# A change to a kernel

A Trainium2 kernel in Tile for eight cores. Each change is traced through the code before it is run; then its result is given, and at the end why.

## The inputs

From the reference program:

~~~python
kernel_name = 'mk_flamingo_gated_d1_seqx_r4_59e8da'
~~~

The reference program's inputs, by name, type and shape, before any split over the cores:

~~~text
x: bfloat16 [4, 512, 512]
fside_BxS2xS2_0: bfloat16 [4, 512, 512]
ctx_1024: bfloat16 [4, 512, 256]
g_xattn: bfloat16 [1]
g_ffn: bfloat16 [1]
L0_ffn_gate_w: bfloat16 [16, 512]
L0_ffn_w_gate: bfloat16 [16, 512, 352]
L0_ffn_w_up: bfloat16 [16, 512, 352]
L0_ffn_w_down: bfloat16 [16, 352, 512]
L0_ffn_ws_gate: bfloat16 [512, 704]
L0_ffn_ws_up: bfloat16 [512, 704]
L0_ffn_ws_down: bfloat16 [704, 512]
~~~

## The kernel

This version passes the check below. Parts that the changes do not touch are left out, as marked.

~~~python
import concourse.bass as bass
from concourse import mybir
from concourse.libnrt import ArmIdentity, get_dma_mask_from_physical
F32 = mybir.dt.float32
BF = mybir.dt.bfloat16
F16 = mybir.dt.float16
I32 = mybir.dt.int32
U32 = mybir.dt.uint32
ALU = mybir.AluOpType
AF = mybir.ActivationFunctionType
AX = mybir.AxisListType
E = mybir.EngineType
GROUPS = [list(range(8))]
CORES = ("core_a", "core_b", "hbm")
PAIRS = ("core_a", "core_b")
EPS = 1e-6
LN_EPS = 1e-5
MAGIC = 1536.0
BIG = 2048.0
ROWS = 2304
MCH = [(0, 128), (128, 128), (256, 96)]
SCH = [(0, 128), (128, 128), (256, 128), (384, 128), (512, 128), (640, 64)]
def input_shard_spec():
    return {
        "x": (PAIRS, "hbm", None),
        "fside_BxS2xS2_0": (PAIRS, None, None),
        "ctx_1024": (PAIRS, None, None),
        "L0_ffn_w_gate": (CORES, None, None),
        "L0_ffn_w_up": (CORES, None, None),
        "L0_ffn_w_down": (CORES, None, None),
    }
def kernel(tc, ins, outs):
    nc = tc.nc
    V, S, G, T = nc.vector, nc.scalar, nc.gpsimd, nc.tensor
# ... lines 35 to 37 left out
    def after(ins_, *events):
        for e in events:
            tc.add_manual_dep(
                ins_.ins, e.ins.name,
                mybir.DependencyInfo(mybir.DependencyClass.Sync, mybir.DependencyReason.DATA),
                reason="load order",
            )
        return ins_
# ... lines 46 to 53 left out
    ):
        def st(shape, dt=F32, name=None, pool=None, **k):
            return (pool or sp).tile(shape, dt, name=name, **k)
        def ps(shape, dt=F32):
            return pp.tile(shape, dt, name="ps", tag="ps")
        def fl(t):
            return t[:].rearrange("p a b -> p (a b)")
        pid = nc.partition_id()
        x_sb = st([128, 2, 512], BF, "x_sb", wp)
        for j in range(2):
            nc.sync.dma_start(out=x_sb[:, j], in_=x_in[0, j * 128:(j + 1) * 128])
        w_sb = st([128, 4, 512], BF, "w_sb", wp)
        for c in range(2):
            nc.sync.dma_start(out=w_sb[:, 2 * c:2 * c + 2], in_=w_in[0, 256 * c:256 * c + 256].rearrange("(c p) d -> p c d", p=128))
        dw_sb = st([128, 4, 256], BF, "dw_sb", wp)
        gw_sb = st([16, 512], BF, "gw_sb", wp)
        nc.sync.dma_start(out=gw_sb[:], in_=ins["L0_ffn_gate_w"][:, :])
        gx_sb = st([128, 2], BF, "gx_sb", wp)
        nc.sync.dma_start(out=gx_sb[:, 0:1], in_=ins["g_xattn"][:].rearrange("(o k) -> o k", o=1).broadcast_to([128, 1]))
        nc.sync.dma_start(out=gx_sb[:, 1:2], in_=ins["g_ffn"][:].rearrange("(o k) -> o k", o=1).broadcast_to([128, 1]))
        par = pid % 2
        spp = nc.sync.partition_id()
        for o in range(2):
            at = ((spp + o) % 2) * 128
            nc.sync.dma_start(out=dw_sb[:, :, o * 128:o * 128 + 128], in_=dw_in[0].rearrange("(c p) i -> p c i", p=128)[:, :, bass.ds(at, 128)])
        xg = nc.dram_tensor("xg", [2560, 512], BF)
        wt = nc.dram_tensor("wt", [2560, 16], F16)
        yp = nc.dram_tensor("yp", [ROWS, 512], BF)
        e255d = nc.dram_tensor("e255d", [16, 512], BF)
        amx_all = st([128, 8, 8], F32, "amx_all")
        ama_all = st([128, 8, 3], F32, "ama_all")
        wq = st([128, 2, 514], F32, "wq")
        m_all = st([128, 8, 32], F16, "m_all")
        parts = [st([128, 8, 256], BF, f"parts{q}") for q in range(4)]
        fin_all = [st([128, 8, 256], BF, f"fin_all{q}") for q in range(4)]
        zero = st([128, 1024], BF, "zero", cp)
        V.memset(zero[:, 0:512], 0.0)
        lneps = st([128, 1], F32, "lneps", cp)
        V.memset(lneps[:], LN_EPS)
        warm = st([128, 1], F32, "warm", cp)
        def table(f):
            S.activation(warm[:], lneps[:], f)
        table(AF.Sqrt)
        iota_i = st([128, 128], I32, "iota_i", cp)
        G.iota(iota_i[:], pattern=[[1, 128]], base=0, channel_multiplier=0)
        col_i = st([128, 1], I32, "col_i", cp)
        G.iota(col_i[:], pattern=[[0, 1]], base=0, channel_multiplier=1)
        iota_f = st([128, 128], F32, "iota_f", cp)
        V.tensor_copy(iota_f[:], iota_i[:])
        col = st([128, 1], F32, "col", cp)
        V.tensor_copy(col[:], col_i[:])
        id32 = st([128, 128], F32, "id32", cp)
        V.tensor_scalar(out=id32[:], in0=iota_f[:], scalar1=col[:], scalar2=None, op0=ALU.is_equal)
        idb = st([128, 128], BF, "idb", cp)
        V.tensor_copy(idb[:], id32[:])
        id16 = st([128, 128], F16, "id16", cp)
        S.copy(id16[:], id32[:])
        hot = fp.tile([128, 512], F32, name="hot")
        def heat(n, cols=512):
            for _ in range(n):
                T.matmul(hot[:, 0:cols], zero[:, 0:128], zero[:, 0:cols], start=True, stop=True)
        heat(6)
        cc_ctx = tc.collective(
            replica_groups=GROUPS, sems=16,
            shared_outs=[amx_all[:], ama_all[:], wq[:], xg[:, :], wt[:, :], m_all[:], e255d[:, :]]
            + [t[:] for t in parts] + [t[:] for t in fin_all],
        )
        with cc_ctx as cc:
            sems = cc.sems
            def send(i, dst, src, **kind):
                return cc.remote_dma_broadcast_einops(dst, src, remote_sem=sems[i], **kind)
            def bcast(i, dst, src, **kind):
                inc = send(i, dst, src, **kind)
                return cc.wait_inc(sems[i], inc, acquire=[dst])
            def stats(src, j, mv):
                b6 = rp.tile([128, 6], F32, name="b6")
                V.bn_stats(out=b6[:], in_=src)
                V.bn_aggr(out=mv[:, j], in_=b6[:])
            def rowbc(colt, n, b=None, lo=0):
                b = b or ps([128, n, 128])
                for c in range(n):
                    T.transpose(b[:, lo + c], colt[:, lo + c:lo + c + 1].broadcast_to([128, 128]), id32[:])
                return b
# ... lines 137 to 158 left out
            def iota_part(i):
                G.tensor_scalar(out=iotaL[:, 32 * i:32 * i + 32], in0=iota_i[:, 32 * i:32 * i + 32].unsqueeze(2).broadcast_to([128, 32, 16]), scalar1=-BIG, scalar2=None, op0=ALU.add)
            iota_part(0)
            mv = st([128, 2, 2], F32, "mv")
            sd = st([128, 2], F32, "sd")
            rs = st([128, 2], F32, "rs")
# ... lines 165 to 168 left out
            for j in range(2):
                stats(x_sb[:, j], j, mv)
                S.activation(sd[:, j:j + 1], mv[:, j, 1:2], AF.Sqrt, bias=lneps[:])
            pT = []
            for j in range(2):
                V.reciprocal(rs[:, j:j + 1], sd[:, j:j + 1])
                V.tensor_scalar(out=xn[:, j], in0=x_sb[:, j], scalar1=mv[:, j, 0:1], scalar2=rs[:, j:j + 1], op0=ALU.subtract, op1=ALU.mult)
                p = ps([128, 4, 128])
                for c in range(4):
                    T.transpose(p[:, c], xn[:, j, c * 128:(c + 1) * 128], id32[:])
                pT.append(p)
            heat(4)
            for c in range(2):
                S.activation(aw[:, 2 * c:2 * c + 2], w_sb[:, 2 * c:2 * c + 2], AF.Abs)
            ta = st([128, 2, 512], BF, "ta")
            V.tensor_tensor(out=ta[:, 0], in0=aw[:, 0], in1=aw[:, 1], op=ALU.max)
            V.tensor_reduce(out=amx[:, 0], in_=pT[0][:], axis=AX.X, op=ALU.max, apply_absolute_value=True)
            V.tensor_reduce(out=amx[:, 1], in_=pT[1][:], axis=AX.X, op=ALU.max, apply_absolute_value=True)
            got1 = bcast(0, amx_all[:], fl(amx), repeat="R p f -> S p R f")
            G.memset(zero[:, 512:1024], 0.0)
            iota_part(1)
            iota_part(2)
            for j in range(2):
                S.activation(ax[:, j], xn[:, j], AF.Abs)
            t1w = st([128, 512], BF, "t1w")
            V.tensor_tensor(out=ta[:, 1], in0=aw[:, 2], in1=aw[:, 3], op=ALU.max)
            V.tensor_tensor(out=t1w[:], in0=ta[:, 0], in1=ta[:, 1], op=ALU.max)
            def colmax_t(t, n):
                p = ps([128, n, 128], BF)
                for c in range(n):
                    T.transpose(p[:, c], t[:, c * 128:(c + 1) * 128], idb[:])
                return p
            def colmax(p, n, name):
                m = st([128, n], F32, name + "m")
                V.tensor_reduce(out=m[:], in_=p[:], axis=AX.X, op=ALU.max, apply_absolute_value=True)
                m1 = st([128, n], F32, name + "m1")
                V.tensor_scalar(out=m1[:], in0=m[:], scalar1=EPS, scalar2=None, op0=ALU.max)
                r = st([128, n], F32, name + "r")
                V.reciprocal(r[:], m1[:])
                return r
            gwc = st([16, 512], F32, "gwc", cp)
            gsum = st([16, 1], F32, "gsum", cp)
            gmean = st([16, 1], F32, "gmean", cp)
            gwT = st([128, 4, 16], F32, "gwT", cp)
            cp_ = colmax_t(t1w, 4)
            gjunk = st([16, 512], BF, "gjunk", cp)
            S.activation(gjunk[:], gw_sb[:], AF.Copy, accum_out=gsum[:])
            pm1 = st([128, 4], F32, "pm1")
            V.tensor_reduce(out=pm1[:], in_=amx_all[:, bass.ds((pid // 2) * 2, 2)].rearrange("p r (j c) -> p c r j", c=4), axis=AX.XY, op=ALU.max)
            wr = colmax(cp_, 4, "cw")
            dwT = st([128, 2, 512], BF, "dwT")
# ... lines 220 to 226 left out
            def cd_max(o):
                V.tensor_reduce(out=cdm[:, o:o + 1], in_=dwT[:, o], axis=AX.X, op=ALU.max, apply_absolute_value=True)
# ... lines 229 to 235 left out
            def load_expert(k, got=None):
                a = st([128, 4, 352], BF, f"wg{k}", wp)
                ld = nc.sync.dma_start(out=a[:], in_=ins["L0_ffn_w_gate"][k].rearrange("(c p) i -> p c i", p=128))
                if got is not None:
                    after(ld, got)
                b = st([128, 4, 352], BF, f"wu{k}", wp)
                nc.sync.dma_start(out=b[:], in_=ins["L0_ffn_w_up"][k].rearrange("(c p) i -> p c i", p=128))
                c = st([128, 3, 512], BF, f"wd{k}", wp)
                nc.sync.dma_start(out=c[:, 0:2], in_=ins["L0_ffn_w_down"][k, 0:256].rearrange("(c p) h -> p c h", p=128))
                nc.sync.dma_start(out=c[0:96, 2], in_=ins["L0_ffn_w_down"][k, 256:352])
                wg.append(a); wu.append(b); wd.append(c)
            load_expert(0)
            def smooth(mx, n, wr, name):
                pm = mx
                q = st([128, n], F32, name + "q")
                V.scalar_tensor_tensor(out=q[:], in0=pm[:], scalar=EPS, in1=wr[:], op0=ALU.max, op1=ALU.mult)
                s = st([128, n], F32, name + "s")
                S.activation(s[:], q[:], AF.Sqrt)
                s2 = st([128, n], F32, name + "s2")
                V.tensor_scalar(out=s2[:], in0=s[:], scalar1=EPS, scalar2=None, op0=ALU.max)
                r = st([128, n], F32, name + "r")
                V.reciprocal(r[:], s2[:])
                return s2, r
# ... lines 259 to 266 left out
            def scales(rm, sc, inv):
                V.tensor_scalar(out=sc, in0=rm, scalar1=EPS, scalar2=1.0 / 127.0, op0=ALU.max, op1=ALU.mult)
                V.reciprocal(inv, sc)
            def rowmax(mag, row, acc, n):
                junk = rp.tile([128, n], BF, name=f"junk{n}")
                V.tensor_tensor_reduce(out=junk[:], in0=mag, in1=row, scale=1.0, scalar=0.0, op0=ALU.mult, op1=ALU.max, accum_out=acc)
            def quant(src, inv, nk, eng=None):
                q = rp.tile([128, nk * 128], F16, name=f"q{nk}{eng is V}")
                if eng is V:
                    V.tensor_scalar(out=q[:], in0=src, scalar1=inv, scalar2=MAGIC, op0=ALU.mult, op1=ALU.add)
                else:
                    S.activation(q[:], src, AF.Copy, scale=inv, bias=MAGIC)
                p = ps([128, nk, 128], F16)
                for k in range(nk):
                    T.transpose(p[:, k], q[:, k * 128:(k + 1) * 128], id16[:])
                return p
            def evac(eng, dst, p):
                if eng is S:
                    S.activation(dst, p[:], AF.Copy, bias=-MAGIC)
                else:
                    V.tensor_scalar(out=dst, in0=p[:], scalar1=-MAGIC, scalar2=None, op0=ALU.add)
# ... lines 288 to 301 left out
            def mine(t, i):
                return t[:, bass.ds(par + 2 * i, 1)].rearrange("p o d -> p (o d)")
            def w_max(i):
                rowmax(mine(aw, i), fl(sb), w1_(wm, i), 512)
            def x_max(j):
                rowmax(ax[:, j], fl(rb), w1_(xm, j), 512)
            def sc_(rm, sc):
                V.tensor_scalar(out=sc, in0=rm, scalar1=EPS, scalar2=1.0 / 127.0, op0=ALU.max, op1=ALU.mult)
# ... lines 310 to 331 left out
            for arm in tc.SwitchCoreId([E.Pool], n=128):
# ... lines 333 to 336 left out
                cc.remote_dma(wq[:, 1], wq[:, 0], remote_sem=sems[4], pid=to.pnc, routing_id=to.rid, dma_engine_mask=mask)
                gotp = cc.wait_inc(sems[4], bin(back).count("1"), acquire=[wq[:, 1]])
            xscb_p = rowbc(xsc, 2)
            xscb = st([128, 256], F32, "xscb")
# ... lines 341 to 368 left out
            def hid(o, i):
                V.scalar_tensor_tensor(out=hs[:, o, i], in0=hp[o, i][:], scalar=w1_(scales_of(o), i), in1=xscb[:], op0=ALU.mult, op1=ALU.mult)
                if i == 0:
                    S.activation(sg[:, o], hs[:, o, 0], AF.Silu)
            def unit(o):
                V.tensor_tensor(out=aT[:, o], in0=sg[:, o], in1=hs[:, o, 1], op=ALU.mult)
            def unit_max(o):
                V.tensor_reduce(out=ama[:, o:o + 1], in_=aT[:, o], axis=AX.X, op=ALU.max, apply_absolute_value=True)
# ... lines 377 to 386 left out
            for c in range(4):
                T.transpose(pg[:, c], gwc[:, c * 128:(c + 1) * 128], id32[0:16, 0:16])
            got2 = bcast(1, ama_all[:], ama[:], repeat="R p f -> S p R f")
            xT = xs[:, 0].bitcast(BF).rearrange("p (j c q) -> p j c q", j=2, c=4)
            pxT = ps([128, 2, 4, 128], BF)
            for j in range(2):
                for c in range(4):
                    T.transpose(pxT[:, j, c], x_sb[:, j, c * 128:(c + 1) * 128], idb[:])
            table(AF.Sqrt)
            S.copy(gwT[:], pg[:])
            S.copy(xT, pxT[:])
            tmp3 = st([128, 4, 16], F32, "tmp3")
            def split3(eng, src, pieces, n):
                t = tmp3[:, 0:n]
                eng.tensor_copy(pieces[:, :, 0], src[:])
                eng.tensor_tensor(out=t, in0=src[:], in1=pieces[:, :, 0], op=ALU.subtract)
                eng.tensor_copy(pieces[:, :, 1], t)
                eng.tensor_tensor(out=pieces[:, :, 2], in0=t, in1=pieces[:, :, 1], op=ALU.subtract)
            def sum3(out_, p):
                V.tensor_reduce(out=out_[:], in_=p[:].rearrange("p a s e -> p a e s"), axis=AX.X, op=ALU.add)
            gw3 = st([128, 4, 3, 16], BF, "gw3")
            split3(G, gwT, gw3, 4)
            lgx_p = ps([128, 2, 3, 16])
            heat(11)
            fl2 = st([128, 2], F32, "fl2")
            V.scalar_tensor_tensor(out=fl2[:], in0=ama[:, 0:2], scalar=EPS, in1=dr[:], op0=ALU.max, op1=ALU.mult)
            V.tensor_scalar(out=fl2[:], in0=fl2[:], scalar1=EPS * EPS, scalar2=None, op0=ALU.max)
            load_expert(1, gotp)
            wsd = st([128, 6, 512], BF, "wsd", wp)
            after(nc.sync.dma_start(out=wsd[:, 0:5], in_=ins["L0_ffn_ws_down"][0:640].rearrange("(c p) h -> p c h", p=128)), got2)
            nc.sync.dma_start(out=wsd[0:64, 5], in_=ins["L0_ffn_ws_down"][640:704])
            nc.sync.dma_start(out=xg[1024:1280].rearrange("(p j) d -> p (j d)", j=2), in_=zero[:, 0:1024])
            nc.sync.dma_start(out=wt[1024:1280].rearrange("(p j) d -> p (j d)", j=2), in_=zero[:, 0:32].bitcast(F16))
            yz = yp[:, :].rearrange("(q p j) d -> p q (j d)", p=128, j=2)
            def zero_rows(q0, q1):
                return nc.sync.dma_start(out=yz[:, q0:q1], in_=zero[:, 0:1024].unsqueeze(1).broadcast_to([128, q1 - q0, 1024]))
            zero_rows(0, 5)
            pair = (pid // 2) * 2 + (pid + 1) % 2
            q3 = st([128, 2], F32, "q3")
            V.tensor_tensor(out=q3[:], in0=ama_all[:, bass.ds(pair, 1), 1:3].rearrange("p o c -> p (o c)"), in1=dr[:], op=ALU.mult)
            V.tensor_tensor(out=q3[:], in0=q3[:], in1=fl2[:], op=ALU.max)
            s3 = st([128, 2], F32, "s3")
            S.activation(s3[:], q3[:], AF.Sqrt)
            r3 = st([128, 2], F32, "r3")
            V.reciprocal(r3[:], s3[:])
            asT = st([128, 2, 256], F32, "asT")
            dm = st([128, 4], F32, "dm")
            am = st([128, 2], F32, "am")
            dsc = st([128, 4], F32, "dsc")
            dinv = st([128, 4], F32, "dinv")
            asc = st([128, 2], F32, "asc")
            ainv = st([128, 2], F32, "ainv")
            dst = st([128, 4], F32, "dst")
            dqT = st([128, 2, 512], BF, "dqT")
            aqT = st([128, 2, 256], BF, "aqT")
            def ds_mul(eng, o, half):
                cs = slice(256 * half, 256 * half + 256)
                if eng is S:
                    S.activation(ws[:, o, cs], dwT[:, o, cs], AF.Copy, scale=s3[:, o:o + 1])
                else:
                    V.tensor_scalar(out=ws[:, o, cs], in0=dwT[:, o, cs], scalar1=s3[:, o:o + 1], scalar2=None, op0=ALU.mult)
            def rows(src, b):
                p = ps([128, 2, 256])
                for c in range(2):
                    for o in range(2):
                        T.transpose(p[:, c, o * 128:(o + 1) * 128], src[:, o, 256 * b + c * 128:256 * b + c * 128 + 128], id32[:])
                return p
            qd = st([128, 4, 256], F16, "qd")
            qb = ws[:, 0].bitcast(BF).rearrange("p (a b) -> p a b", a=4)
            def quant_pair(p, inv, dst_, engs, ev, at=None):
                q = [rp.tile([128, 256], F16, name=f"qd{engs[c] is V}")[:] if at is None else qd[:, at + c] for c in range(2)]
# ... lines 458 to 468 left out
            def ints(c):
                V.tensor_scalar(out=qb[:, c], in0=qd[:, c], scalar1=-MAGIC, scalar2=None, op0=ALU.add)
            def row_max(p, m):
                V.tensor_reduce(out=m, in_=p[:], axis=AX.X, op=ALU.max, apply_absolute_value=True)
# ... lines 473 to 498 left out
            dscb_p = rowbc(dst, 4)
            dscb = st([128, 512], F32, "dscb")
            te0 = quant_pair(pd0, dinv[:, 0:2], dqT[:, :, 0:256], (S, S), V, 0)
            te1 = quant_pair(pd1, dinv[:, 2:4], dqT[:, :, 256:512], (S, S), V, 2)
            sc_(am[:], asc[:])
            sum3(lgx, lgx_p)
            V.reciprocal(ainv[:], asc[:])
            ints(0)
            ta_ = quant_pair(pa_, ainv, aqT[:], (S, V), V)
# ... lines 508 to 510 left out
            evac(S, dqT[:, :, 0:256], te0)
            S.copy(dscb[:], fl(dscb_p))
            gs_ = st([128, 4, 16], F32, "gs_")
            gs3 = st([128, 4, 3, 16], BF, "gs3")
            gp = ps([128, 2, 3, 16])
            gq = st([128, 2, 16], F32, "gq")
            gq3 = st([128, 2, 3, 16], BF, "gq3")
            G.tensor_tensor(out=gs_[:], in0=gwT[:], in1=dst[:].unsqueeze(2).broadcast_to([128, 4, 16]), op=ALU.mult)
            split3(G, gs_, gs3, 4)
            for k in range(2):
                for c in range(4):
                    T.matmul(gp[:, k].rearrange("p s e -> p (s e)"), qb[:, c, k * 128:(k + 1) * 128], gs3[:, c].rearrange("p s e -> p (s e)"), start=(c == 0), stop=(c == 3))
            evac(V, dqT[:, :, 256:512], te1)
            evac(V, aqT[:], ta_)
            sum3(gq, gp)
            split3(V, gq, gq3, 2)
            x1 = st([128, 2, 512], F32, "x1")
            m8 = st([128, 2, 8], F32, "m8")
            i8 = st([128, 2, 8], U32, "i8")
            mv2 = st([128, 2, 2], F32, "mv2")
            sd2 = st([128, 2], F32, "sd2")
            rs2 = st([128, 2], F32, "rs2")
            nb = st([128, 2], F32, "nb")
            nrs = st([128, 2], F32, "nrs")
            xb = st([128, 2, 512], BF, "xb")
            t1 = st([128, 2, 512], F32, "t1")
            yp_ = []
            for j in range(2):
                y = ps([128, 512])
                for k in range(2):
                    T.matmul(y[:], aqT[:, k, j * 128:(j + 1) * 128], dqT[:, k], start=(k == 0), stop=(k == 1))
                yp_.append(y)
            hiT = st([128, 4, 256], BF, "hiT")
            o12 = st([128, 2, 2, 16], F32, "o12")
            own = st([128, 2, 16], F16, "own")
            lg = st([128, 2, 16], F32, "lg")
            b6 = st([128, 6], F32, "b6x")
            S.activation(t1[:, 1], yp_[1][:], AF.Copy, scale=asc[:, 1:2])
            G.tensor_tensor(out=t1[:, 1], in0=t1[:, 1], in1=dscb[:], op=ALU.mult)
            V.scalar_tensor_tensor(out=t1[:, 0], in0=yp_[0][:], scalar=asc[:, 0:1], in1=dscb[:], op0=ALU.mult, op1=ALU.mult)
            lg2 = ps([128, 2, 3, 16])
            for j in range(2):
                for k in range(2):
                    T.matmul(lg2[:, j].rearrange("p s e -> p (s e)"), aqT[:, k, j * 128:(j + 1) * 128], gq3[:, k].rearrange("p s e -> p (s e)"), start=(k == 0), stop=(k == 1))
            heat(6)
            V.tensor_tensor(out=x1[:, 0], in0=t1[:, 0], in1=x_sb[:, 0], op=ALU.add)
            sum3(lg, lg2)
            V.bn_stats(out=b6[:], in_=x1[:, 0])
            V.scalar_tensor_tensor(out=lg[:, 0], in0=lg[:, 0], scalar=asc[:, 0:1], in1=lgx[:, 0], op0=ALU.mult, op1=ALU.add)
            V.bn_aggr(out=mv2[:, 0], in_=b6[:])
            V.scalar_tensor_tensor(out=lg[:, 1], in0=lg[:, 1], scalar=asc[:, 1:2], in1=lgx[:, 1], op0=ALU.mult, op1=ALU.add)
            for j in range(2):
                V.max(out=m8[:, j], in_=lg[:, j])
            G.tensor_tensor(out=x1[:, 1], in0=t1[:, 1], in1=x_sb[:, 1], op=ALU.add)
            heat(6)
            z = st([128, 2], F32, "z")
            e2 = st([128, 2, 2], F32, "e2")
            def gather_x(j, lo=0, hi=512):
                return send(3, xg[1280 * j:1280 * j + 1024, lo:hi].rearrange("(r p) d -> r p d", r=8), xb[:, j, lo:hi], repeat="R p f -> S R p f", local_sem=sems[14])
            S.activation(sd2[:, 0:1], mv2[:, 0, 1:2], AF.Sqrt, bias=lneps[:])
            V.reciprocal(rs2[:, 0:1], sd2[:, 0:1])
            V.tensor_scalar(out=xb[:, 0], in0=x1[:, 0], scalar1=mv2[:, 0, 0:1], scalar2=rs2[:, 0:1], op0=ALU.subtract, op1=ALU.mult)
            inc = gather_x(0, 0, 256)
            for j in range(2):
                V.max_index(out=i8[:, j], in_max=m8[:, j], in_values=lg[:, j])
            for e in range(2):
                V.tensor_tensor(out=o12[:, e], in0=iota_f[:, 0:16].unsqueeze(1).broadcast_to([128, 2, 16]), in1=i8[:, :, e:e + 1].broadcast_to([128, 2, 16]), op=ALU.is_equal)
            V.tensor_tensor(out=own[:], in0=o12[:, 0], in1=o12[:, 1], op=ALU.add)
            bcast(2, m_all[:], fl(own), repeat="R p f -> S p R f")
            inc += gather_x(0, 256, 512)
            sum1 = st([128, 2], F32, "sum1")
            nmean = st([128, 1], F32, "nmean")
            S.activation(t1[:, 1], x1[:, 1], AF.Copy, accum_out=sum1[:, 0:1])
            S.activation(nmean[:], sum1[:, 0:1], AF.Copy, scale=-1.0 / 512.0)
            S.activation(t1[:, 1], x1[:, 1], AF.Square, bias=nmean[:], accum_out=sum1[:, 1:2])
            S.activation(sd2[:, 1:2], sum1[:, 1:2], AF.Sqrt, bias=lneps[:], scale=1.0 / 512.0)
            Mk = st([128, 2, 16], F16, "Mk")
            Mkf = fl(Mk)
            cnt = st([32, 1], F16, "cnt")
            ge = st([128, 2, 16], F32, "ge")
            lo = st([128, 2, 16], F16, "lo")
            heat(5)
            R = st([128, 2, 16, 2], F16, "R")
            L = st([128, 2, 128, 16], F16, "L")
            idx = st([128, 2, 2], U32, "idx")
            row = st([128, 2, 2], U32, "row")
            spare = st([128, 2, 2], F32, "spare")
            xe = st([128, 2, 2, 512], BF, "xe")
            xw = st([128, 2, 2, 16], F16, "xw")
            table(AF.Exp)
            V.reciprocal(rs2[:, 1:2], sd2[:, 1:2])
            V.tensor_scalar(out=xb[:, 1], in0=x1[:, 1], scalar1=nmean[:], scalar2=rs2[:, 1:2], op0=ALU.add, op1=ALU.mult)
            inc += gather_x(1)
            heat(2)
            pxb = []
            for j in range(2):
                p = ps([128, 4, 128], BF)
                for c in range(4):
                    T.transpose(p[:, c], xb[:, j, c * 128:(c + 1) * 128], idb[:])
                pxb.append(p)
                heat(1)
            V.tensor_scalar(out=nrs[:], in0=rs2[:], scalar1=-1.0, scalar2=None, op0=ALU.mult)
            V.tensor_copy(Mk[:].rearrange("p k (r j) -> p k r j", j=2),
                          m_all[:].rearrange("p r (j e) -> p r j e", j=2)[:, :, :, bass.ds(pid * 2, 2)].rearrange("p r j k -> p k r j"))
            pcnt = ps([32, 1])
            T.matmul(pcnt[:], Mkf, ones[:, 0:1], start=True, stop=True)
            pos = ps([128, 2, 16])
            T.matmul(fl(pos), utri[:], Mkf, start=True, stop=False)
            T.matmul(fl(pos), nbig[:], Mkf, start=False, stop=False)
            V.tensor_tensor(out=nb[:], in0=m8[:, :, 0], in1=nrs[:], op=ALU.mult)
            V.tensor_copy(cnt[:], pcnt[:])
            T.matmul(fl(pos), cnt[:].broadcast_to([32, 128]), ut32[:], start=False, stop=True)
            heat(2)
            V.tensor_scalar(out=ge[:], in0=pos[:], scalar1=128.0 - BIG, scalar2=None, op0=ALU.is_ge)
            V.scalar_tensor_tensor(out=lo[:], in0=ge[:], scalar=-128.0, in1=pos[:], op0=ALU.mult, op1=ALU.add)
            G.tensor_tensor(out=R[:, :, :, 1], in0=vc[:].unsqueeze(1).broadcast_to([128, 2, 16]), in1=ge[:], op=ALU.mult)
            G.tensor_tensor(out=R[:, :, :, 0], in0=vc[:].unsqueeze(1).broadcast_to([128, 2, 16]), in1=R[:, :, :, 1], op=ALU.subtract)
            for j in range(2):
                hc = S.copy(hiT[:, :, j * 128:(j + 1) * 128], pxb[j][:])
                if j == 0:
                    after(zero_rows(5, 7), hc)
            for j in range(2):
                ex = rp.tile([128, 16], F32, name="ex")
                S.activation(ex[:], lg[:, j], AF.Exp, bias=nb[:, j:j + 1], scale=rs2[:, j:j + 1], accum_out=z[:, j:j + 1])
                S.activation(e2[:, j], m8[:, j, 0:2], AF.Exp, bias=nb[:, j:j + 1], scale=rs2[:, j:j + 1])
            table(AF.Silu)
            pi_ = ps([128, 2, 32, 2])
            pi = [pi_[:, k] for k in range(2)]
            def slots(k, i):
                V.tensor_tensor(out=L[:, k, :, i:i + 8], in0=iotaL[:, :, i:i + 8], in1=lo[:, k, i:i + 8].unsqueeze(1).broadcast_to([128, 128, 8]), op=ALU.is_equal)
            last_gather = [None]
            def locate(k):
                for i in range(16):
                    T.matmul(pi[k], L[:, k, :, i], R[:, k, i].unsqueeze(1).broadcast_to([128, 32, 2]), start=(i == 0), stop=(i == 15))
            def index(k):
                V.tensor_scalar(out=idx[:, k], in0=pi[k][:, 0], scalar1=1024.0, scalar2=None, op0=ALU.add)
            def rows(k):
                V.scalar_tensor_tensor(out=spare[:, k], in0=pi[k][:, 0], scalar=0.0, in1=dump[:], op0=ALU.is_equal, op1=ALU.mult)
                V.scalar_tensor_tensor(out=row[:, k], in0=pi[k][:, 0], scalar=1024.0, in1=spare[:, k], op0=ALU.add, op1=ALU.add)
            def gather(k):
                for hh in range(2):
                    last_gather[0] = G.indirect_dma_start(out=xe[:, k, hh], out_offset=None, in_=xg[:, :],
                                         in_offset=bass.IndirectOffsetOnAxis(ap=idx[:, k, hh:hh + 1], axis=0))
            aS = st([128, 6, 256], BF, "aS")
            def up_mm(wt, xT, o, n):
                p = ps([128, 256])
                for k in range(4):
                    T.matmul(p[0:n], wt[:, k, o:o + n], xT[:, k], start=(k == 0), stop=(k == 3))
                return p
            def up_act(dst, pgt, put, n):
                gs = rp.tile([128, 256], F32, name="gs")
                S.activation(gs[0:n], pgt[0:n], AF.Silu)
                V.tensor_tensor(out=dst, in0=gs[0:n], in1=put[0:n], op=ALU.mult)
            def up_piece(wt_g, wt_u, xT, dst, o, n):
                up_act(dst, up_mm(wt_g, xT, o, n), up_mm(wt_u, xT, o, n), n)
            def shared(m):
                o, n = SCH[m]
                up_piece(wsg, wsu, hiT, aS[0:n, m], o, n)
            def weigh(k):
                for hh in (1, 0):
                    G.indirect_dma_start(out=xw[:, k, hh], out_offset=None, in_=wt[:, :],
                                         in_offset=bass.IndirectOffsetOnAxis(ap=idx[:, k, hh:hh + 1], axis=0))
# ... lines 673 to 683 left out
            up_act(aS[:, 0], sg0, su0, 128)
            cc.wait_inc(sems[3], inc, acquire=[xg[:, :]])
            gather(0)
            rz = st([128, 2], F32, "rz")
            V.reciprocal(rz[:], z[:])
            ew = st([128, 2, 2], F32, "ew")
            w12 = st([128, 2, 2, 16], F32, "w12")
            wown = st([128, 2, 16], F16, "wown")
            V.tensor_tensor(out=ew[:], in0=e2[:], in1=rz[:].unsqueeze(2).broadcast_to([128, 2, 2]), op=ALU.mult)
            for e in range(2):
                V.tensor_tensor(out=w12[:, e], in0=o12[:, e], in1=ew[:, :, e:e + 1].broadcast_to([128, 2, 16]), op=ALU.mult)
            V.tensor_tensor(out=wown[:], in0=w12[:, 0], in1=w12[:, 1], op=ALU.add)
            index(1)
            incw = send(15, wt[:, :].rearrange("(j q) d -> j q d", j=2)[:, 0:1024].rearrange("j (r p) d -> r p j d", r=8), wown[:], repeat="R p j f -> S R p j f")
            gather(1)
            after(zero_rows(7, 9), last_gather[0])
            cc.wait_inc(sems[15], incw, acquire=[wt[:, :]])
            for k in range(2):
                weigh(k)
            up_act(aS[:, 1], sg1, su1, 128)
            for k in range(2):
                rows(k)
            shared(2)
            sg3 = up_mm(wsg, hiT, 384, 128)
            xeT = st([128, 2, 4, 256], BF, "xeT")
            aE = st([128, 2, 3, 256], BF, "aE")
            eo = st([128, 2, 2, 512], BF, "eo")
            e255 = st([128, 2, 512], BF, "e255")
            wsl = st([128, 2, 2], F32, "wsl")
            def turn(k, hh, eng):
                p = ps([128, 4, 128], BF)
                for c in range(4):
                    T.transpose(p[:, c], xe[:, k, hh, c * 128:(c + 1) * 128], idb[:])
                if eng is S:
                    S.copy(xeT[:, k, :, hh * 128:(hh + 1) * 128], p[:])
                else:
                    V.tensor_copy(xeT[:, k, :, hh * 128:(hh + 1) * 128], p[:])
            def slot_w(k):
                V.tensor_copy(wsl[:, k], xw[:, k, :, bass.ds(pid * 2 + k, 1)])
            def gate_up(k, m):
                o, n = MCH[m]
                up_piece(wg[k], wu[k], xeT[:, k], aE[0:n, k, m], o, n)
            def down_e(k, hh):
                p = ps([128, 512])
                for m, (o, n) in enumerate(MCH):
                    T.matmul(p[:], aE[0:n, k, m, hh * 128:(hh + 1) * 128], wd[k][0:n, m], start=(m == 0), stop=(m == 2))
                if hh:
                    S.activation(eo[:, k, 1], p[:], AF.Copy, scale=wsl[:, k, 1:2])
                else:
                    V.tensor_scalar(out=eo[:, k, 0], in0=p[:], scalar1=wsl[:, k, 0:1], scalar2=None, op0=ALU.mult)
                return p
            def scatter(k):
                prev = None
                for hh in (1, 0):
                    sc = G.indirect_dma_start(out=yp[:, :], out_offset=bass.IndirectOffsetOnAxis(ap=row[:, k, hh:hh + 1], axis=0),
                                              in_=eo[:, k, hh], in_offset=None, **({"compute_op": ALU.add} if k == 1 else {}))
                    if prev is not None:
                        tc.declare_no_dep(sc.ins, prev.ins, reason="rows of one expert are distinct")
                    prev = sc
            def half_mm(p, w, o, n, hh, x=0):
                t = slice(hh * 128, hh * 128 + 128)
                for k in range(4):
                    T.matmul(p[0:n, t], w[:, k, o:o + n], xeT[:, x, k, t], start=(k == 0), stop=(k == 3))
# ... lines 747 to 772 left out
            g2, u2, s2b = ps([128, 256]), ps([128, 256]), st([128, 256], F32, "s2b")
            def part(hh, *ms):
                for m in ms:
                    o, n = MCH[m]
                    for c in range(2):
                        T.matmul(pB[hh, c][:], aE[0:n, 1, m, hh * 128:(hh + 1) * 128], wd[1][0:n, m, c * 256:(c + 1) * 256], start=(m == 0), stop=(m == 2))
            def act2(hh):
                t = slice(hh * 128, hh * 128 + 128)
                S.activation(s2b[0:n2, t], g2[0:n2, t], AF.Silu)
            def mul2(hh):
                t = slice(hh * 128, hh * 128 + 128)
                V.tensor_tensor(out=aE[0:n2, 1, 2, t], in0=s2b[0:n2, t], in1=u2[0:n2, t], op=ALU.mult)
            def scaled(hh):
                S.activation(eo[:, 1, hh, 0:256], pB[hh, 0][:], AF.Copy, scale=wsl[:, 1, hh:hh + 1])
                V.tensor_scalar(out=eo[:, 1, hh, 256:512], in0=pB[hh, 1][:], scalar1=wsl[:, 1, hh:hh + 1], scalar2=None, op0=ALU.mult)
# ... lines 788 to 822 left out
            def exchange(q):
                j, h = quarters[q]
                return send(6 + q, parts[q][:], yp[1280 * j:1280 * j + 1024, 256 * h:256 * h + 256], rearrange="R (S p) f -> S p R f", local_sem=sems[14])
            inc6 = [exchange(q) for q in range(3)] + [None]
            cc.wait_inc(sems[5], inc5, acquire=[e255d[:, :]])
            e255s = st([16, 512], BF, "e255s")
            nc.sync.dma_start(out=e255s[:], in_=e255d[:, :])
            fin = [ps([128, 256]) for q in range(4)]
            def down(q):
                j, h = quarters[q]
                cs = slice(256 * h, 256 * h + 256)
                for m, (o, n) in enumerate(SCH):
                    T.matmul(fin[q][:], aS[0:n, m, j * 128:(j + 1) * 128], wsd[0:n, m, cs], start=(m == 0), stop=False)
            def late(q):
                j, h = quarters[q]
                T.matmul(fin[q][:], wvT[:, j], e255s[:, 256 * h:256 * h + 256], start=False, stop=False)
# ... lines 839 to 847 left out
            def combine(q):
                j, h = quarters[q]
                cc.wait_inc(sems[6 + q], inc6[q], acquire=[parts[q][:]])
                for r in range(8):
                    T.matmul(fin[q][:], idb[:], parts[q][:, r], start=False, stop=(r == 7))
                V.scalar_tensor_tensor(out=fin_all[q][:, 0], in0=fin[q][:], scalar=tg[:, 1:2], in1=x1[:, j, 256 * h:256 * h + 256], op0=ALU.mult, op1=ALU.add)
            def deliver(qs, then=None):
                for arm in tc.SwitchCoreId([E.Pool, E.SP], n=128):
                    me = arm.logical % 8
                    base = arm.logical - me
                    dst0 = ArmIdentity(phys[base], n=128).pa
                    if then is not None and not me:
                        inc6[then] = exchange(then)
                    for q in qs:
                        j, h = quarters[q]
                        if me:
                            mask = get_dma_mask_from_physical(arm.pa.phys, dst0.phys)
                            cc.remote_dma(fin_all[q][:, me], fin_all[q][:, 0], remote_sem=sems[10 + q], pid=dst0.pnc, routing_id=dst0.rid, dma_engine_mask=mask)
                        else:
                            tot = sum(bin(get_dma_mask_from_physical(ArmIdentity(phys[base + i], n=128).pa.phys, arm.pa.phys)).count("1") for i in range(1, 8))
                            cc.wait_inc(sems[10 + q], tot, acquire=[fin_all[q][:]])
                            nc.sync.dma_start(out=out[:].rearrange("b (r j p) d -> j p (b r) d", r=2, j=2)[j, :, :, 256 * h:256 * h + 256], in_=fin_all[q][:])
                    if then is not None and me:
                        inc6[then] = exchange(then)
            combine(0)
            deliver([0], then=3)
            combine(1)
            down(3)
            late(3)
            combine(2)
            combine(3)
            deliver([1, 2, 3])
            cc.wait_inc(sems[14], 7 * G.remote_dma_broadcast_local_sem_inc, acquire_for_writing=[yp[:, :], xb[:]], block_collective=True)
~~~

## The check

Each version is built for the chip and then run in the instruction-level simulator with its race detector on. The run must end, and the outputs must be finite and agree with the reference within bounds. A version can fail by a data race, a semaphore race, a deadlock, NaN or inf, wrong values, a read of memory that it has not written, or a refusal by the build. The simulator fills memory that was never written with NaN and refuses most reads of bytes that still belong to an earlier tile. Tile gives a tile its slot at its first write; tiles of one tag take their slots in the order in which the code first writes them, while other ready work may be reordered; a deadlock over slots is found when the kernel is built. The race detector takes semaphore waits and drains, with what follows from them, as order. Queue order serves between TensorE's matmuls and transposes, except in the row-tile case below; on another engine it does not order a compute instruction's write after an earlier compute instruction's read, whatever the distance. It also counts as data races, when nothing orders them, two engines on one PSUM bank and 32-partition quadrant, reads included; two matmuls from different row tiles of one tiling mode into one bank and quadrant; and two Pool instructions in which different Q7 cores both read or both write the same 16 partitions, the cores being counted from each operand's start partition. A wait on an engine's compute instruction covers its earlier compute instructions. Most reads of SBUF or PSUM bytes last written under another tensor's name are refused, padding included.

## Change 1, to the kernel above

~~~diff
--- before.py
+++ after.py
@@ -6,6 +6,7 @@
 F16 = mybir.dt.float16
 I32 = mybir.dt.int32
 U32 = mybir.dt.uint32
+U16 = mybir.dt.uint16
 ALU = mybir.AluOpType
 AF = mybir.ActivationFunctionType
 AX = mybir.AxisListType
@@ -76,7 +77,7 @@
         for o in range(2):
             at = ((spp + o) % 2) * 128
             nc.sync.dma_start(out=dw_sb[:, :, o * 128:o * 128 + 128], in_=dw_in[0].rearrange("(c p) i -> p c i", p=128)[:, :, bass.ds(at, 128)])
-        xg = nc.dram_tensor("xg", [2560, 512], BF)
+        xg = nc.dram_tensor("xg", [2560, 514], U16)
         wt = nc.dram_tensor("wt", [2560, 16], F16)
         yp = nc.dram_tensor("yp", [ROWS, 512], BF)
         e255d = nc.dram_tensor("e255d", [16, 512], BF)
@@ -86,7 +87,7 @@
         m_all = st([128, 8, 32], F16, "m_all")
         parts = [st([128, 8, 256], BF, f"parts{q}") for q in range(4)]
         fin_all = [st([128, 8, 256], BF, f"fin_all{q}") for q in range(4)]
-        zero = st([128, 1024], BF, "zero", cp)
+        zero = st([128, 1056], BF, "zero", cp)
         V.memset(zero[:, 0:512], 0.0)
         lneps = st([128, 1], F32, "lneps", cp)
         V.memset(lneps[:], LN_EPS)
@@ -185,7 +186,7 @@
             V.tensor_reduce(out=amx[:, 0], in_=pT[0][:], axis=AX.X, op=ALU.max, apply_absolute_value=True)
             V.tensor_reduce(out=amx[:, 1], in_=pT[1][:], axis=AX.X, op=ALU.max, apply_absolute_value=True)
             got1 = bcast(0, amx_all[:], fl(amx), repeat="R p f -> S p R f")
-            G.memset(zero[:, 512:1024], 0.0)
+            G.memset(zero[:, 512:1056], 0.0)
             iota_part(1)
             iota_part(2)
             for j in range(2):
@@ -415,7 +416,7 @@
             wsd = st([128, 6, 512], BF, "wsd", wp)
             after(nc.sync.dma_start(out=wsd[:, 0:5], in_=ins["L0_ffn_ws_down"][0:640].rearrange("(c p) h -> p c h", p=128)), got2)
             nc.sync.dma_start(out=wsd[0:64, 5], in_=ins["L0_ffn_ws_down"][640:704])
-            nc.sync.dma_start(out=xg[1024:1280].rearrange("(p j) d -> p (j d)", j=2), in_=zero[:, 0:1024])
+            nc.sync.dma_start(out=xg[1024:1280].rearrange("(p j) d -> p (j d)", j=2), in_=zero[:, 0:1028].bitcast(U16))
             nc.sync.dma_start(out=wt[1024:1280].rearrange("(p j) d -> p (j d)", j=2), in_=zero[:, 0:32].bitcast(F16))
             yz = yp[:, :].rearrange("(q p j) d -> p q (j d)", p=128, j=2)
             def zero_rows(q0, q1):
@@ -523,16 +524,20 @@
             evac(V, dqT[:, :, 256:512], te1)
             evac(V, aqT[:], ta_)
             sum3(gq, gp)
-            split3(V, gq, gq3, 2)
+            split3(G, gq, gq3, 2)
             x1 = st([128, 2, 512], F32, "x1")
             m8 = st([128, 2, 8], F32, "m8")
             i8 = st([128, 2, 8], U32, "i8")
-            mv2 = st([128, 2, 2], F32, "mv2")
             sd2 = st([128, 2], F32, "sd2")
-            rs2 = st([128, 2], F32, "rs2")
+            rs2 = st([128, 2, 1], F32, "rs2")
             nb = st([128, 2], F32, "nb")
             nrs = st([128, 2], F32, "nrs")
             xb = st([128, 2, 512], BF, "xb")
+            xcb = st([128, 2, 512], BF, "xcb")
+            sq = st([128, 2, 512], BF, "sq")
+            sum1 = st([128, 2], F32, "sum1")
+            mean = st([128, 2], F32, "mean")
+            var = st([128, 2], F32, "var")
             t1 = st([128, 2, 512], F32, "t1")
             yp_ = []
             for j in range(2):
@@ -544,33 +549,29 @@
             o12 = st([128, 2, 2, 16], F32, "o12")
             own = st([128, 2, 16], F16, "own")
             lg = st([128, 2, 16], F32, "lg")
-            b6 = st([128, 6], F32, "b6x")
+            z = st([128, 2], F32, "z")
+            e2 = st([128, 2, 2], F32, "e2")
+            def centered(j):
+                V.tensor_scalar(out=mean[:, j:j + 1], in0=sum1[:, j:j + 1], scalar1=1.0 / 512.0, scalar2=mv[:, j, 0:1], op0=ALU.mult, op1=ALU.add)
+                V.scalar_tensor_tensor(out=xcb[:, j], in0=t1[:, j], scalar=mean[:, j:j + 1], in1=x_sb[:, j], op0=ALU.subtract, op1=ALU.add)
+            def gather_x(j, lo=0, hi=512):
+                return send(3, xg[1280 * j:1280 * j + 1024, lo:hi].rearrange("(r p) d -> r p d", r=8), xcb[:, j, lo:hi].bitcast(U16), repeat="R p f -> S R p f", local_sem=sems[14])
+            V.scalar_tensor_tensor(out=t1[:, 0], in0=yp_[0][:], scalar=asc[:, 0:1], in1=dscb[:], op0=ALU.mult, op1=ALU.mult, accum_out=sum1[:, 0:1])
             S.activation(t1[:, 1], yp_[1][:], AF.Copy, scale=asc[:, 1:2])
-            G.tensor_tensor(out=t1[:, 1], in0=t1[:, 1], in1=dscb[:], op=ALU.mult)
-            V.scalar_tensor_tensor(out=t1[:, 0], in0=yp_[0][:], scalar=asc[:, 0:1], in1=dscb[:], op0=ALU.mult, op1=ALU.mult)
             lg2 = ps([128, 2, 3, 16])
             for j in range(2):
                 for k in range(2):
                     T.matmul(lg2[:, j].rearrange("p s e -> p (s e)"), aqT[:, k, j * 128:(j + 1) * 128], gq3[:, k].rearrange("p s e -> p (s e)"), start=(k == 0), stop=(k == 1))
             heat(6)
-            V.tensor_tensor(out=x1[:, 0], in0=t1[:, 0], in1=x_sb[:, 0], op=ALU.add)
+            centered(0)
+            inc = gather_x(0, 0, 256)
+            G.tensor_tensor(out=t1[:, 1], in0=t1[:, 1], in1=dscb[:], op=ALU.mult)
+            S.activation(sq[:, 0], xcb[:, 0], AF.Square, accum_out=var[:, 0:1])
             sum3(lg, lg2)
-            V.bn_stats(out=b6[:], in_=x1[:, 0])
-            V.scalar_tensor_tensor(out=lg[:, 0], in0=lg[:, 0], scalar=asc[:, 0:1], in1=lgx[:, 0], op0=ALU.mult, op1=ALU.add)
-            V.bn_aggr(out=mv2[:, 0], in_=b6[:])
-            V.scalar_tensor_tensor(out=lg[:, 1], in0=lg[:, 1], scalar=asc[:, 1:2], in1=lgx[:, 1], op0=ALU.mult, op1=ALU.add)
+            for j in range(2):
+                V.scalar_tensor_tensor(out=lg[:, j], in0=lg[:, j], scalar=asc[:, j:j + 1], in1=lgx[:, j], op0=ALU.mult, op1=ALU.add)
             for j in range(2):
                 V.max(out=m8[:, j], in_=lg[:, j])
-            G.tensor_tensor(out=x1[:, 1], in0=t1[:, 1], in1=x_sb[:, 1], op=ALU.add)
-            heat(6)
-            z = st([128, 2], F32, "z")
-            e2 = st([128, 2, 2], F32, "e2")
-            def gather_x(j, lo=0, hi=512):
-                return send(3, xg[1280 * j:1280 * j + 1024, lo:hi].rearrange("(r p) d -> r p d", r=8), xb[:, j, lo:hi], repeat="R p f -> S R p f", local_sem=sems[14])
-            S.activation(sd2[:, 0:1], mv2[:, 0, 1:2], AF.Sqrt, bias=lneps[:])
-            V.reciprocal(rs2[:, 0:1], sd2[:, 0:1])
-            V.tensor_scalar(out=xb[:, 0], in0=x1[:, 0], scalar1=mv2[:, 0, 0:1], scalar2=rs2[:, 0:1], op0=ALU.subtract, op1=ALU.mult)
-            inc = gather_x(0, 0, 256)
             for j in range(2):
                 V.max_index(out=i8[:, j], in_max=m8[:, j], in_values=lg[:, j])
             for e in range(2):
@@ -578,12 +579,13 @@
             V.tensor_tensor(out=own[:], in0=o12[:, 0], in1=o12[:, 1], op=ALU.add)
             bcast(2, m_all[:], fl(own), repeat="R p f -> S p R f")
             inc += gather_x(0, 256, 512)
-            sum1 = st([128, 2], F32, "sum1")
-            nmean = st([128, 1], F32, "nmean")
-            S.activation(t1[:, 1], x1[:, 1], AF.Copy, accum_out=sum1[:, 0:1])
-            S.activation(nmean[:], sum1[:, 0:1], AF.Copy, scale=-1.0 / 512.0)
-            S.activation(t1[:, 1], x1[:, 1], AF.Square, bias=nmean[:], accum_out=sum1[:, 1:2])
-            S.activation(sd2[:, 1:2], sum1[:, 1:2], AF.Sqrt, bias=lneps[:], scale=1.0 / 512.0)
+            S.activation(sq[:, 1], t1[:, 1], AF.Copy, accum_out=sum1[:, 1:2])
+            centered(1)
+            inc += gather_x(1, 0, 256)
+            S.activation(sq[:, 1], xcb[:, 1], AF.Square, accum_out=var[:, 1:2])
+            S.activation(sd2[:], var[:], AF.Sqrt, bias=lneps[:], scale=1.0 / 512.0)
+            G.tensor_tensor(out=x1[:, 0], in0=t1[:, 0], in1=x_sb[:, 0], op=ALU.add)
+            heat(6)
             Mk = st([128, 2, 16], F16, "Mk")
             Mkf = fl(Mk)
             cnt = st([32, 1], F16, "cnt")
@@ -595,44 +597,45 @@
             idx = st([128, 2, 2], U32, "idx")
             row = st([128, 2, 2], U32, "row")
             spare = st([128, 2, 2], F32, "spare")
-            xe = st([128, 2, 2, 512], BF, "xe")
+            xe = st([128, 2, 2, 514], U16, "xe")
             xw = st([128, 2, 2, 16], F16, "xw")
             table(AF.Exp)
-            V.reciprocal(rs2[:, 1:2], sd2[:, 1:2])
-            V.tensor_scalar(out=xb[:, 1], in0=x1[:, 1], scalar1=nmean[:], scalar2=rs2[:, 1:2], op0=ALU.add, op1=ALU.mult)
-            inc += gather_x(1)
-            heat(2)
-            pxb = []
-            for j in range(2):
-                p = ps([128, 4, 128], BF)
-                for c in range(4):
-                    T.transpose(p[:, c], xb[:, j, c * 128:(c + 1) * 128], idb[:])
-                pxb.append(p)
-                heat(1)
-            V.tensor_scalar(out=nrs[:], in0=rs2[:], scalar1=-1.0, scalar2=None, op0=ALU.mult)
             V.tensor_copy(Mk[:].rearrange("p k (r j) -> p k r j", j=2),
                           m_all[:].rearrange("p r (j e) -> p r j e", j=2)[:, :, :, bass.ds(pid * 2, 2)].rearrange("p r j k -> p k r j"))
+            V.reciprocal(rs2[:, :, 0], sd2[:])
+            inc += send(3, xg[:, 512:514].rearrange("(j q) d -> j q d", j=2)[:, 0:1024].rearrange("j (r p) d -> r p j d", r=8), rs2[:].bitcast(U16), repeat="R p j f -> S R p j f")
+            inc += gather_x(1, 256, 512)
             pcnt = ps([32, 1])
             T.matmul(pcnt[:], Mkf, ones[:, 0:1], start=True, stop=True)
             pos = ps([128, 2, 16])
             T.matmul(fl(pos), utri[:], Mkf, start=True, stop=False)
             T.matmul(fl(pos), nbig[:], Mkf, start=False, stop=False)
+            V.tensor_copy(cnt[:], pcnt[:])
+            for j in range(2):
+                V.tensor_scalar(out=xb[:, j], in0=xcb[:, j], scalar1=rs2[:, j], scalar2=None, op0=ALU.mult)
+            V.tensor_scalar(out=nrs[:], in0=rs2[:, :, 0], scalar1=-1.0, scalar2=None, op0=ALU.mult)
             V.tensor_tensor(out=nb[:], in0=m8[:, :, 0], in1=nrs[:], op=ALU.mult)
-            V.tensor_copy(cnt[:], pcnt[:])
             T.matmul(fl(pos), cnt[:].broadcast_to([32, 128]), ut32[:], start=False, stop=True)
+            pxb = []
+            for j in range(2):
+                p = ps([128, 4, 128], BF)
+                for c in range(4):
+                    T.transpose(p[:, c], xb[:, j, c * 128:(c + 1) * 128], idb[:])
+                pxb.append(p)
             heat(2)
             V.tensor_scalar(out=ge[:], in0=pos[:], scalar1=128.0 - BIG, scalar2=None, op0=ALU.is_ge)
             V.scalar_tensor_tensor(out=lo[:], in0=ge[:], scalar=-128.0, in1=pos[:], op0=ALU.mult, op1=ALU.add)
             G.tensor_tensor(out=R[:, :, :, 1], in0=vc[:].unsqueeze(1).broadcast_to([128, 2, 16]), in1=ge[:], op=ALU.mult)
             G.tensor_tensor(out=R[:, :, :, 0], in0=vc[:].unsqueeze(1).broadcast_to([128, 2, 16]), in1=R[:, :, :, 1], op=ALU.subtract)
+            G.tensor_tensor(out=x1[:, 1], in0=t1[:, 1], in1=x_sb[:, 1], op=ALU.add)
             for j in range(2):
                 hc = S.copy(hiT[:, :, j * 128:(j + 1) * 128], pxb[j][:])
                 if j == 0:
                     after(zero_rows(5, 7), hc)
             for j in range(2):
                 ex = rp.tile([128, 16], F32, name="ex")
-                S.activation(ex[:], lg[:, j], AF.Exp, bias=nb[:, j:j + 1], scale=rs2[:, j:j + 1], accum_out=z[:, j:j + 1])
-                S.activation(e2[:, j], m8[:, j, 0:2], AF.Exp, bias=nb[:, j:j + 1], scale=rs2[:, j:j + 1])
+                S.activation(ex[:], lg[:, j], AF.Exp, bias=nb[:, j:j + 1], scale=rs2[:, j], accum_out=z[:, j:j + 1])
+                S.activation(e2[:, j], m8[:, j, 0:2], AF.Exp, bias=nb[:, j:j + 1], scale=rs2[:, j])
             table(AF.Silu)
             pi_ = ps([128, 2, 32, 2])
             pi = [pi_[:, k] for k in range(2)]
@@ -711,9 +714,11 @@
             e255 = st([128, 2, 512], BF, "e255")
             wsl = st([128, 2, 2], F32, "wsl")
             def turn(k, hh, eng):
+                rows_ = xe[:, k, hh, 0:512].bitcast(BF)
+                V.tensor_scalar(out=rows_, in0=rows_, scalar1=xe[:, k, hh, 512:514].bitcast(F32), scalar2=None, op0=ALU.mult)
                 p = ps([128, 4, 128], BF)
                 for c in range(4):
-                    T.transpose(p[:, c], xe[:, k, hh, c * 128:(c + 1) * 128], idb[:])
+                    T.transpose(p[:, c], xe[:, k, hh, c * 128:(c + 1) * 128].bitcast(BF), idb[:])
                 if eng is S:
                     S.copy(xeT[:, k, :, hh * 128:(hh + 1) * 128], p[:])
                 else:
@@ -877,4 +882,4 @@
             combine(2)
             combine(3)
             deliver([1, 2, 3])
-            cc.wait_inc(sems[14], 7 * G.remote_dma_broadcast_local_sem_inc, acquire_for_writing=[yp[:, :], xb[:]], block_collective=True)
+            cc.wait_inc(sems[14], 8 * G.remote_dma_broadcast_local_sem_inc, acquire_for_writing=[yp[:, :], xcb[:]], block_collective=True)
~~~

### Trace

1. Hunks in order.
- `U16` is added.
- `xg` becomes [2560, 514] U16, with rows of 1028 B. `zero` grows to 1056 columns, and its second memset covers 512:1056.
- The zero fill of `xg[1024:1280]` takes `zero[:, 0:1028]`.
- `split3` for `gq3` moves to G.
- `mv2`, `b6x` and `nmean` go. `xcb`, `sq`, `mean` and `var` come, `sum1` moves up, and `rs2` becomes [128, 2, 1].
- `centered` replaces bn_stats. The gathers send `xcb`, and `accum_out` appears on a V `scalar_tensor_tensor`.
- `rs2` is sent into columns 512:514 on `sems[3]`. `xb` becomes local only.
- PSUM order is now pcnt, pos, pxb0, pxb1.
- `xe` is U16 of 514, and `turn` scales it in place.
- The final wait takes 8 increments and acquires `xcb`.

2. Fill shapes. `xg[1024:1280]` is 256 rows, and `(p j) d -> p (j d)` with j=2 gives [128, 1028]. The source `zero[:, 0:1028].bitcast(U16)` is [128, 1028]. Its bytes come from `V.memset(zero[:, 0:512])` and `G.memset(zero[:, 512:1056])`, and 1028 is below 1056. The other users stop at column 1024. An empty slot (pi = 0, idx = 1024) thus reads zeros in all 514 columns, and 0 times 0 is 0. No NaN enters there.

3. Are all columns of the gathered token rows written? For j=0, `gather_x(0, 0, 256)` and `gather_x(0, 256, 512)` cover rows 0..1023, columns 0..511. For j=1 the two sends cover rows 1280..2303. The `rs2` send views `xg[:, 512:514]` as [2, 1280, 2], keeps 0:1024, and splits to r=8, p=128, j=2, d=2. Its source `rs2[:].bitcast(U16)` is [128, 2, 2], and "R p j f" matches. For r=7, p=127, j=1 the row is 1280+1023 = 2303, the same row as the data. The zero fill's rows 1024..1279 meet none of these, so the writers are disjoint.

4. Is anything read before arrival? `inc` sums five sends: 0a, 0b, 1a, rs2, 1b. The only printed wait on `sems[3]` is `cc.wait_inc(sems[3], inc, acquire=[xg[:, :]])`, before `gather(0)`, and it asks for the full sum. No partial threshold exists that a different send could satisfy. The five sends have five returned values added, including the narrow one. The order among sends is immaterial.

5. Local counts. Sends with `local_sem=sems[14]` before the change: three gathers and four exchanges (three in the list, one through `then=3`), giving 7. Now there are four `gather_x` calls plus four exchanges, giving 8. The `rs2` send passes no `local_sem`, as the `wown` send does not, so it must not be counted. The constant 8 agrees. The sources are `xcb` and `yp`, and the acquire list names `xcb`. After `centered`, does anything write `xcb`? `S.activation(sq...)` and the `xb` product only read it. `rs2` is not rewritten either.

6. Alignment and types in `turn`. The slot (k, hh) starts at (2k+hh)*1028 B: 0, 1028, 2056, 3084. The scale sits 1024 B further, at 1024, 2052, 3080, 4108, all multiples of 4, so the fp32 view meets the element rule. `rows_` starts on 4 bytes too. The scalar is [128, 1] fp32 and the row [128, 512] BF. Input and output are the same addresses. The Trainium skill's Vector engine page warns about partially overlapping operands in two-port modes; with exact coincidence, each port writes only elements that it has itself read. The scale columns lie outside the output. The transpose sees BF in, BF `p`, BF `idb`. Bitcasts stay under the name `xe`.

7. The indirect DMA takes U16 rows of 514 into U16 `xe[:, k, hh]` of 514, so there is no cast. The offset on axis 0 steps by the new row. `idx` arithmetic is unchanged.

8. Statistics. x1 = t1 + x_sb, so its mean is sum(t1)/512 + mean(x_sb). `mv[:, j, 0:1]` comes from `stats(x_sb[:, j], j, mv)`, and `scalar1=1.0 / 512.0, scalar2=mv` forms exactly that. `xcb` = (t1 - mean) + x_sb. `var` holds the sum of squares, and `sd2` = sqrt(var/512 + LN_EPS). The reciprocal gives `rs2` for both columns. bf16 now rounds twice, once centered and once scaled; relative error stays of bf16 size. Logits come from `aqT`, `gq3`, `lgx`, and not from `xb`, so routing does not move with that rounding.

9. Does `accum_out` on `scalar_tensor_tensor` add? j=1 uses an ACTIVATE Copy accumulator, which sums. For j=0, op1 is mult and the reduction operator is not spelled out. The Trainium skill does not say which one this instruction uses, so a small doubt stays; no printed line shows it failing.

10. t1 lifetimes. t1[:, 1] is written by S, multiplied in place by G, read by S into `sq[:, 1]`, by `centered(1)`, and late by `x1[:, 1]` on G. The old junk writes into t1[:, 1] are gone, so the late read sees the product. t1[:, 0] is not rewritten before `x1[:, 0]`. `sq[:, 1]` is written twice by S, the first as junk only. `x1` is next read in `combine`. Tile orders these across engines.

11. G work. `split3(G, gq, ...)` reads `gq`, which is SBUF, filled by V from `gp`; no PSUM operand reaches G. `tmp3` is shared by three splits on G, all starting at partition 0, so each Q7 core touches its own 16 partitions. `dscb` and `x_sb` are SBUF.

12. Slot order. pcnt is freed by the `cnt` copy. pos gets its last matmul after `cnt`, and that matmul stands before the transposes on T, needing nothing from `xb`. On V, `cnt` precedes `xb`, then `nrs` and `nb`, then `ge` and `lo`, which read pos. pxb0 and pxb1 are read by S. Before them, yp_0, yp_1 and lg2 are drained by V and S work that needs no later slot. No cycle appears. `bcast(2)` waits for `own`, which needs only logits, on every core alike.

13. Space grows by about 4 KiB (`xcb`, `sq`); the total cannot be formed from the printed parts. The calls of `turn` are left out, and every call scales its own half; whether some unseen line scales a half twice cannot be read.

14. Weighing. No fault was found. The riskiest new access is the fp32 scale read from `xe[..., 512:514]`, closed by the full-sum wait on `sems[3]` and the `rs2` send's matching rows. Remaining doubts are the accumulator's operator, space and unseen `turn` calls. The forecast is a pass.

Verdict before the run: it passes the check (chance of passing: 77 in 100).

### Result

The version passed the check.

## Why change 1 passed

A near version produced NaN or inf:

~~~text
concourse.bass_interp.WorkerFailure: Worker process crashed during simulation: 1 (exit code 1), 7 (exit code 1)
Worker 1 raised bass_rust.NonfiniteError: rs2_895 has 3 nan elements, 0.5859375%
(The other workers' errors are in this exception's `raised`, and on stderr.)
~~~

From that version to this one (the hunks that bear on the fault; 2 others are left out):

~~~diff
--- before.py
+++ after.py
@@ -77,5 +78,5 @@
             at = ((spp + o) % 2) * 128
             nc.sync.dma_start(out=dw_sb[:, :, o * 128:o * 128 + 128], in_=dw_in[0].rearrange("(c p) i -> p c i", p=128)[:, :, bass.ds(at, 128)])
-        xg = nc.dram_tensor("xg", [2560, 528], BF)
+        xg = nc.dram_tensor("xg", [2560, 514], U16)
         wt = nc.dram_tensor("wt", [2560, 16], F16)
         yp = nc.dram_tensor("yp", [ROWS, 512], BF)
@@ -555,5 +556,5 @@
                 V.scalar_tensor_tensor(out=xcb[:, j], in0=t1[:, j], scalar=mean[:, j:j + 1], in1=x_sb[:, j], op0=ALU.subtract, op1=ALU.add)
             def gather_x(j, lo=0, hi=512):
-                return send(3, xg[1280 * j:1280 * j + 1024, lo:hi].rearrange("(r p) d -> r p d", r=8), xcb[:, j, lo:hi], repeat="R p f -> S R p f", local_sem=sems[14])
+                return send(3, xg[1280 * j:1280 * j + 1024, lo:hi].rearrange("(r p) d -> r p d", r=8), xcb[:, j, lo:hi].bitcast(U16), repeat="R p f -> S R p f", local_sem=sems[14])
             V.scalar_tensor_tensor(out=t1[:, 0], in0=yp_[0][:], scalar=asc[:, 0:1], in1=dscb[:], op0=ALU.mult, op1=ALU.mult, accum_out=sum1[:, 0:1])
             S.activation(t1[:, 1], yp_[1][:], AF.Copy, scale=asc[:, 1:2])
@@ -597,5 +598,5 @@
             row = st([128, 2, 2], U32, "row")
             spare = st([128, 2, 2], F32, "spare")
-            xe = st([128, 2, 2, 528], BF, "xe")
+            xe = st([128, 2, 2, 514], U16, "xe")
             xw = st([128, 2, 2, 16], F16, "xw")
             table(AF.Exp)
@@ -603,5 +604,5 @@
                           m_all[:].rearrange("p r (j e) -> p r j e", j=2)[:, :, :, bass.ds(pid * 2, 2)].rearrange("p r j k -> p k r j"))
             V.reciprocal(rs2[:, :, 0], sd2[:])
-            inc += send(3, xg[:, 512:514].rearrange("(j q) d -> j q d", j=2)[:, 0:1024].rearrange("j (r p) d -> r p j d", r=8), rs2[:].bitcast(BF), repeat="R p j f -> S R p j f")
+            inc += send(3, xg[:, 512:514].rearrange("(j q) d -> j q d", j=2)[:, 0:1024].rearrange("j (r p) d -> r p j d", r=8), rs2[:].bitcast(U16), repeat="R p j f -> S R p j f")
             inc += gather_x(1, 256, 512)
             pcnt = ps([32, 1])
@@ -714,8 +715,9 @@
             wsl = st([128, 2, 2], F32, "wsl")
             def turn(k, hh, eng):
-                V.tensor_scalar(out=xe[:, k, hh, 0:512], in0=xe[:, k, hh, 0:512], scalar1=xe[:, k, hh, 512:514].bitcast(F32), scalar2=None, op0=ALU.mult)
+                rows_ = xe[:, k, hh, 0:512].bitcast(BF)
+                V.tensor_scalar(out=rows_, in0=rows_, scalar1=xe[:, k, hh, 512:514].bitcast(F32), scalar2=None, op0=ALU.mult)
                 p = ps([128, 4, 128], BF)
                 for c in range(4):
-                    T.transpose(p[:, c], xe[:, k, hh, c * 128:(c + 1) * 128], idb[:])
+                    T.transpose(p[:, c], xe[:, k, hh, c * 128:(c + 1) * 128].bitcast(BF), idb[:])
                 if eng is S:
                     S.copy(xeT[:, k, :, hh * 128:(hh + 1) * 128], p[:])
~~~

The place most likely to break was the fp32 scale carried as raw halves in a row of 16-bit elements. `rs2` is fp32; `rs2[:].bitcast(U16)` splits each value into two 16-bit pieces, and the low piece is an arbitrary bit pattern.

In the near version the same send used `rs2[:].bitcast(BF)`. A low half whose bf16 exponent bits are all ones, with a nonzero mantissa, reads as NaN although the fp32 value is finite. The message fits: `rs2_895 has 3 nan elements, 0.5859375%`. That share is 3 of 512, and `rs2` as 16-bit elements is 128 × 2 × 2 = 512; as fp32 it would be 256. So the counted view is the bf16 one. The message names no instruction, but the send is the only printed line that views `rs2` as bf16.

The rule comes from the message with the code: the simulator checks a float-typed read for non-finite values, and an integer view is not so read. U16 `xg` and `xe` keep the halves integers through the push and the indirect gather. Only `xe[:, k, hh, 512:514].bitcast(F32)` and the bf16 row views restore the float types.

Arrival is kept by `cc.wait_inc(sems[3], inc, acquire=[xg[:, :]])`: it executes nothing itself, but later reads of `xg` wait for all five sends' count.

On a chip. No chip run of this version is shown, and a pass in the simulator leaves that open.

The trace in hindsight. The forecast was right, but the trace did not reach the risk the near version met. Steps 3, 6 and 7 checked shapes, alignment and "no cast" without asking why the views are U16 and not BF; step 2's "No NaN enters there" covers only empty slots. Step 14 named the right bytes, closed by arrival and matching rows alone. Step 9 rested on the accumulator's operator, step 13 on unprinted space and `turn` calls; the pass settles space, and no fault from the other two showed in the check.

To carry over. When fp32 values are moved as pairs of 16-bit elements inside a bf16 row, check the type of every view on the way: a bf16 view of the low half can be NaN to the simulator, an integer view cannot.
